# A change to a kernel

A Trainium2 kernel in raw Bass. Each change is traced through the code before it is run; then its result is given, and at the end why.

## The inputs

The reference program's inputs, by name, type and shape:

~~~text
x: float32 [8, 512, 256]
ctx_1024: float32 [8, 512, 256]
L0_xattn_w_proj: float32 [256, 256]
L0_xattn_b_proj: float32 [256]
L0_ffn_Wg: float32 [8, 256]
L0_ffn_W1: float32 [8, 682, 256]
L0_ffn_W2: float32 [8, 682, 256]
L0_ffn_W3: float32 [8, 256, 682]
~~~

## The kernel

This version passes the check below. Parts that the changes do not touch are left out, as marked.

~~~python
from contextlib import ExitStack
import concourse.bass as bass
from concourse import mybir
ALU = mybir.AluOpType
ACT = mybir.ActivationFunctionType
AX = mybir.AxisListType
F32 = mybir.dt.float32
F16 = mybir.dt.float16
I32 = mybir.dt.int32
U32 = mybir.dt.uint32
P = 128
B, T, W = 8, 512, 256
H, D = 16, 16
NT = T // P
PAIRS = H // 2
STACK = 3 * D
QROWS = STACK + 1
E, HID = 8, 682
FULL = HID // P
HC = FULL + 1
HALF = P // 2
UP = (2 * FULL + 1) * P
TOKENS = B * T
SLOTS = 256
SUB = SLOTS // P
FIRM_TILES = 2 * TOKENS // SLOTS
FFN_TILES = FIRM_TILES + E - 1
REGION = TOKENS + SLOTS
ROW = W + 2
WSCALE = 256.0
EPS = 1e-5
C_ID = 0
C_U = C_ID + P
C_LT = C_U + P
C_LE = C_LT + E * E
C_TRASH = C_LE + E * E
C_TOK = C_TRASH + SUB
C_REG = C_TOK + NT
C_CNT = C_REG + E
NCNT = TOKENS // SLOTS
C_K = C_CNT + NCNT
C_KS = C_K + FFN_TILES
C_E = C_KS + FFN_TILES
C_ROW = C_E + E
C_EPS = C_ROW + 1
C_POW = C_EPS + 1
C_ONE = C_POW + 1
NCONST = C_ONE + 1
def constants():
# ... lines 50 to 61 left out
    c[:, C_K:C_K + FFN_TILES] = np.arange(FFN_TILES)
    c[:, C_KS:C_KS + FFN_TILES] = SLOTS * np.arange(FFN_TILES) - E * REGION
    c[:, C_E:C_E + E] = e
    c[:, C_ROW] = p % 64 == STACK
    c[:, C_EPS] = EPS
    c[:, C_POW] = -0.5
    c[:, C_ONE] = 1.0
    return c
MISC = [
    (1, "max", 3, 0), (2, "heads", 2, -1), (5, "prefix", 0, -2), (8, "max", 0, 1), (9, "heads", 3, -1),
    (11, "turn", 0, -1), (12, "turn", 1, -1), (14, "project", 0, -1), (15, "project", 1, -1),
    (16, "max", 1, 1), (17, "heads", 0, 0), (20, "turn_q", 0, 2), (21, "turn_q", 1, 2),
    (23, "turn_z", 0, -1), (24, "turn_z", 1, -1), (25, "max", 2, 1), (26, "heads", 1, 0),
    (27, "logits", 0, -1), (29, "turn_l", 0, -1),
]
FIRST, LAST = -2, B + 1
LOOP = (2, B - 2)
def active(lag, it):
    return 0 <= it + lag < B
def misc_before(it):
    return sum(active(lag, i) for i in range(FIRST, it) for _, _, _, lag in MISC)
class Iteration:
    def __init__(self, it, kind):
        self.it, self.kind = it, kind
    def has(self, lag):
        return active(lag, self.kind)
    def par(self, lag=0):
        return (self.kind + lag) % 2
    def misc(self, half_slot):
        before = misc_before(self.kind)
        if not isinstance(self.it, int):
            before = misc_before(LOOP[0]) + len(MISC) * (self.it - LOOP[0])
        n, out = 0, []
        for s, name, i, lag in MISC:
            if active(lag, self.kind):
                if s == half_slot:
                    out.append((before + n, name, i, lag))
                n += 1
        return out
    def use(self, lag, name, i):
        n = [k for k, e in enumerate(MISC) if e[1] == name and e[2] == i and e[3] in (lag, lag + 1)][0]
        delta = lag - MISC[n][3]
        if isinstance(self.it, int):
            k = self.kind + delta
            return misc_before(k) + sum(active(e[3], k) for e in MISC[:n])
        assert delta == 0 or n > 2
        return misc_before(LOOP[0]) + len(MISC) * (self.it - LOOP[0] + delta) + n
def hold(eng, passed):
    eng.sem_inc(passed, 1)
def at(b):
    return slice(b, b + 1) if isinstance(b, int) else bass.ds(b, 1)
def iterations(eng, body, prepare=None):
    body(Iteration(FIRST, FIRST))
    if prepare:
        prepare()
    for it in range(FIRST + 1, LOOP[0]):
        body(Iteration(it, it))
    with eng.Fori(0, (LOOP[1] - LOOP[0]) // 2) as i:
        for par in range(2):
            body(Iteration(i * 2 + (LOOP[0] + par), LOOP[0] + par))
    for it in range(LOOP[1], LAST + 1):
        body(Iteration(it, it))
# ... lines 124 to 128 left out
        for par in range(2):
# ... lines 130 to 132 left out
        for par in range(2):
# ... lines 134 to 137 left out
    for step, ahead in steps:
        with eng.If(total > last - ahead):
            step(last, last // 2, last % 2, last)
def ge(eng, sem, value):
    if not isinstance(value, int) or value > 0:
        eng.wait_ge(sem, value)
def bank_of(i):
    return 1 if i == 63 else i % 3
def uses_back(i):
    return {0: 4, 1: 2, 2: 4, 63: 2}.get(i, 3)
class Chain:
    def __init__(self, sem, per):
        self.sem, self.per = sem, per
    def start(self, b):
        self.b, self.n = b, 0
    def step(self, ins):
        self.n += 1
        ins.then_inc(self.sem, 1)
    def wait(self, eng):
        eng.wait_ge(self.sem, self.b * self.per + self.n)
PREP_STAT, PREP_QN = NT * 2, NT * 3
K_PREP = PREP_QN
LN2_STAT, LN2_Z = NT * 2, NT * 3
K_LN2 = LN2_Z
K_ROUTE = 27
ROUTE_SEL, ROUTE_D = 8, 13
def build(nc, xq_l, x_l, v_l, kT_l, wp_l, bias, wg_l, w12_l, w3_l, const, out):
    ctx = ExitStack()
    with ctx:
        def sb(name, shape, dt=F32):
            return ctx.enter_context(nc.sbuf_tensor(name, shape, dt))
        def sem(name):
            return ctx.enter_context(nc.semaphore(name))
        q_dram = nc.dram_tensor("q_parts", (2, 2, PAIRS, QROWS, T), F16, kind="Internal").ap()
        k_dram = nc.dram_tensor("k_parts", (2, 2, PAIRS, STACK, T), F16, kind="Internal").ap()
        z_dram = nc.dram_tensor("slots", ((E + 1) * REGION, ROW), F32, kind="Internal").ap()
        w12_dram = nc.dram_tensor("w12_parts", (E, P, 2, 2, UP), F16, kind="Internal").ap()
        w3_dram = nc.dram_tensor("w3_parts", (E, P, 2, HC * W), F16, kind="Internal").ap()
# ... lines 176 to 189 left out
        def sa(name, shape, dt=F32):
            return att.enter_context(nc.sbuf_tensor(name, shape, dt))
# ... lines 192 to 194 left out
        q_stack = [sa(f"q_stack{i}", [P, H, T], F16) for i in range(2)]
        k_stack = [sa(f"k_stack{i}", [P, PAIRS, T], F16) for i in range(2)]
        v_ext = [sa(f"v_ext{i}", [P, NT, H, 32]) for i in range(2)]
        probs = [sa(f"probs{i}", [P, 4, NT, T]) for i in range(2)]
        heads = [sa(f"heads{i}", [P, T]) for i in range(2)]
# ... lines 200 to 205 left out
        mx = [sa(f"mx{i}", [P, NT, H]) for i in range(2)]
# ... lines 207 to 235 left out
        ps = ctx.enter_context(nc.psum_tensor("ps", [P, 8, T], F32))
        max_bank = [ps[:, i, :] for i in range(3)]
# ... lines 238 to 250 left out
        s_stk = [sem(f"s_stk{g}") for g in range(4)]
        s_mrow = [sem(f"s_mrow{g}") for g in range(4)]
        s_a = sem("s_a")
        s_red = sem("s_red")
# ... lines 255 to 260 left out
        s_mw, s_mr = sem("s_mw"), sem("s_mr")
# ... lines 262 to 276 left out
        s_held = [sem(f"s_held{i}") for i in range(4)]
# ... lines 278 to 291 left out
        def _(sp):
# ... lines 293 to 299 left out
            for r in range(2):
                for par in range(2):
                    sp.dma_start(q_dram[r, par, :, STACK, :], k_stack[0][0:PAIRS, 0, :]).then_inc(s_zq, 16)
            def load_stacks(it, lag, g):
                b, r = it.it + lag, it.par(lag)
                if it.kind + lag < 2 and g == 0:
                    sp.wait_ge(s_cst, 12 if it.kind + lag else 7)
                if g == 0:
                    sp.wait_ge(s_kd, (b + 1) * 96)
                    sp.wait_ge(s_qd, (b + 1) * 96)
                if it.kind + lag >= 2:
                    sp.wait_ge(s_b, (b - 2) * 64 + 16 * (g + 1))
                for par in range(2):
                    lo = 64 * par
                    sp.dma_start(k_stack[r][lo:lo + STACK, 2 * g:2 * g + 2, :],
                                 k_dram[r, par, 2 * g:2 * g + 2].rearrange("a r t -> r a t")).then_inc(s_stk[g], 16)
                    sp.dma_start(q_stack[r][lo:lo + QROWS, 4 * g + par:4 * g + 4:2, :],
                                 q_dram[r, par, 2 * g:2 * g + 2].rearrange("a r t -> r a t")).then_inc(s_stk[g], 16)
            def load_max(it, lag, g):
                b, r = it.it + lag, it.par(lag)
                sp.wait_ge(s_mr, it.use(lag, "max", g) + 1)
                for n in range(4):
                    par, pl = n // 2, n % 2
                    row = 64 * par + STACK
                    sp.dma_start(q_stack[r][row:row + 1, 4 * g + 2 * pl + par, :],
                                 max_row[g % 2][n:n + 1, :]).then_inc(s_mrow[g], 16)
            def body(it):
                if it.kind == 0:
                    sp.wait_ge(s_cst, 10)
                    sp.dma_start(out[TOKENS:TOKENS + SLOTS, :].rearrange("(s p) c -> p s c", p=P),
                                 fill[:, :, 0:W]).then_inc(s_pad, 16)
                    sp.dma_start(z_dram[E * REGION:E * REGION + SLOTS, :].rearrange("(s p) c -> p s c", p=P),
                                 fill[:, :, :]).then_inc(s_pad, 16)
                if it.has(2) and it.kind + 2 >= 1:
                    b = it.it + 2
                    sp.wait_ge(s_kl, b)
                    sp.wait_ge(s_ql, b)
                    sp.dma_start(x_in[:, :, :], xq_l[at(b)].squeeze(0)).then_inc(s_xin, 16)
                    sp.dma_start(kt_in[:, :, :], kT_l[at(b)].squeeze(0)).then_inc(s_kin, 16)
                if it.has(1):
                    b = it.it + 1
                    ge(sp, s_vx, b)
                    sp.dma_start(v_in[:, :, :], v_l[at(b)].squeeze(0)).then_inc(s_vin, 16)
                if it.has(-1):
                    b = it.it - 1
                    if it.kind - 1 >= 1:
                        sp.wait_ge(s_mr, it.use(-2, "project", 1) + 1)
                    sp.dma_start(x_res[:, :, :], x_l[at(b)].squeeze(0)).then_inc(s_xres_ld, 16)
                if it.has(1):
                    load_stacks(it, 1, 3)
                if it.has(0):
                    load_max(it, 0, 3)
                if it.has(2):
                    b, r = it.it + 2, it.par(2)
                    sp.wait_ge(s_kl, b + 1)
                    for j, part in enumerate((0, 1, 0)):
                        for par in range(2):
                            sp.dma_start(k_dram[r, par, :, j * D:(j + 1) * D, :],
                                         k16[part][:, par, :]).then_inc(s_kd, 16)
                if it.has(1):
                    load_max(it, 1, 0)
                    load_max(it, 1, 1)
                if it.has(-1):
                    b = it.it - 1
                    sp.wait_ge(s_mr, it.use(-1, "project", 1) + 1)
                    hold(sp, s_held[3])
                    if it.kind - 1 >= 1:
                        sp.wait_ge(s_x2st, b * 16)
                    sp.dma_start(out_v[at(b)].squeeze(0), x2[:, :, :]).then_inc(s_x2st, 16)
                if it.has(2):
                    b, r = it.it + 2, it.par(2)
                    sp.wait_ge(s_mr, it.use(2, "turn_q", 1) + 1)
                    if it.kind == FIRST:
                        sp.wait_ge(s_zq, 64)
                    for j, part in enumerate((0, 0, 1)):
                        for par in range(2):
                            sp.dma_start(q_dram[r, par, :, j * D:(j + 1) * D, :],
                                         qt16[part][:, par, :]).then_inc(s_qd, 16)
                    for g in range(3):
                        load_stacks(it, 2, g)
                if it.has(1):
                    load_max(it, 1, 2)
            iterations(sp, body)
            sp.wait_ge(s_x2st, 16 * B)
            sp.wait_ge(s_pad, 32)
        @block.gpsimd
        def _(pool):
            nc.gpsimd.memset(scale_w[:, :], WSCALE).then_inc(s_zero, 1)
            nc.gpsimd.memset(ones16[:, :], 1.0).then_inc(s_zero, 1)
            nc.gpsimd.memset(k_stack[0][:, :, :].bitcast(F32), 0.0).then_inc(s_zero, 1)
            pool.wait_ge(s_zero, 3)
            def prepare():
                nc.gpsimd.memset(k_stack[1][:, :, :].bitcast(F32), 0.0).then_inc(s_zero, 1)
                for i in range(2):
                    nc.gpsimd.memset(v_ext[i][:, :, :, :], 0.0).then_inc(s_zero, 1)
# ... lines 395 to 399 left out
            def inverse_root(agg, rs, done, b):
                nc.gpsimd.tensor_tensor(rs[:, :], agg[:, :, 1], con[:, C_EPS:C_EPS + 1].to_broadcast([P, NT]),
                                        ALU.add).then_inc(done, 1)
                pool.wait_ge(done, b * 2 + 1)
                nc.gpsimd.tensor_tensor(rs[:, :], rs[:, :], con[:, C_POW:C_POW + 1].to_broadcast([P, NT]),
                                        ALU.pow).then_inc(done, 1)
            def load_weights(n, e, c):
                size = UP if c < 2 else HC * W
                src = w12_l[at(e), c].squeeze(0) if c < 2 else w3_l[at(e)].squeeze(0)
                pool.dma_start(w_in[:, 0:size], src).then_inc(s_wld, 16)
# ... lines 410 to 426 left out
            def body(it):
                if it.has(-1):
                    b = it.it - 1
                    pool.wait_ge(s_xres_ld, (b + 1) * 16)
                    xb = x_res[:, :, :]
                    nc.gpsimd.tensor_tensor(xb, xb, bias_sb[:, :].unsqueeze(1).broadcast_to([P, NT, W]),
                                            ALU.add).then_inc(s_xres, 1)
                if it.has(1):
                    b, r = it.it + 1, it.par(1)
                    pool.wait_ge(s_vin, (b + 1) * 16)
                    if it.kind + 1 >= 2:
                        pool.wait_ge(s_pv, (b - 1) * 4)
                    v = v_in[:, :, :].rearrange("p i (h d) -> p i h d", h=H)
                    one = con[:, C_ONE:C_ONE + 1].unsqueeze(2).unsqueeze(3).broadcast_to([P, NT, H, D])
                    nc.gpsimd.tensor_tensor(v_ext[r][:, :, :, 0:D], v, one, ALU.mult).then_inc(s_vx, 1)
                if it.has(2):
                    pool.wait_ge(s_prep, (it.it + 2) * K_PREP + PREP_STAT)
                    inverse_root(mv, rstd, s_rstd, it.it + 2)
                if it.has(1):
                    split_weights(it.it + 1, 0, True)
                if it.has(2):
                    pool.wait_ge(s_kh, it.it + 3)
                    nc.gpsimd.tensor_tensor(k16[1][:, :, :], kt_in[:, :, :], k16[0][:, :, :],
                                            ALU.subtract).then_inc(s_kl, 1)
                if it.has(-2) and it.kind < LAST:
                    scatter(pool, it.it - 2)
                if it.has(2):
                    pool.wait_ge(s_qh, it.it + 3)
                    nc.gpsimd.tensor_tensor(q16[1][:, :, :], x_in[:, :, :], q16[0][:, :, :],
                                            ALU.subtract).then_inc(s_ql, 1)
                if it.has(-1):
                    pool.wait_ge(s_ln2, (it.it - 1) * K_LN2 + LN2_STAT)
                    inverse_root(mv2, rstd2, s_rstd2, it.it - 1)
                if it.has(1):
                    split_weights(it.it + 1, 1, True)
                if it.has(-1):
                    b = it.it - 1
                    pool.wait_ge(s_zh, b + 1)
                    nc.gpsimd.tensor_tensor(z_row[0][:, :, W // 2:W].bitcast(F16), x2[:, :, :],
                                            z_row[0][:, :, 0:W // 2].bitcast(F16), ALU.subtract).then_inc(s_zl, 1)
                    pool.wait_ge(s_zl, b + 1)
                    hold(pool, s_held[2])
                    nc.gpsimd.tensor_copy(z_row[1][:, :, 0:W], z_row[0][:, :, 0:W]).then_inc(s_zcp, 1)
                if it.has(1):
                    split_weights(it.it + 1, 2, it.kind + 1 < B - 1)
# ... lines 472 to 474 left out
        def _(act):
            act.wait_ge(s_con, 16)
            def high_weights(it, c):
                n = (it.it + 1) * 3 + c
                size = UP if c < 2 else HC * W
                act.wait_ge(s_wld, (n + 1) * 16)
                if it.kind + 1 >= 1 or c:
                    act.wait_ge(s_wst, n * 32)
                nc.scalar.activation(w_hi[:, 0:size], w_in[:, 0:size], ACT.Copy,
                                     scale=WSCALE).then_inc(s_whi, 1)
            def exponentials(it, s, k):
# ... lines 486 to 491 left out
                nc.scalar.activation(probs[g % 2][:, j, k, :], exp_bank[bank_of(i)], ACT.Exp,
                                     scale=0.25).then_inc(s_exp, 1)
            def misc(it, half_slot):
                for m, name, i, lag in it.misc(half_slot):
                    b = it.it + lag
                    if name not in ("max", "turn", "turn_q", "turn_z", "logits"):
                        continue
                    act.wait_ge(s_mw, m + 1)
                    if name == "max":
                        if (it.kind + lag) * 4 + i >= 2:
                            act.wait_ge(s_mrow[(i + 2) % 4], (b if i < 2 else b + 1) * 64)
                        nc.scalar.copy(max_row[i % 2][:, :], misc16[0:4, 0:T]).then_inc(s_mr, 1)
                    if name in ("turn", "turn_z"):
                        nc.scalar.copy(o_t[:, i, :], misc_bank).then_inc(s_mr, 1)
                    if name == "turn_q":
                        if it.kind + lag >= 1:
                            act.wait_ge(s_qd, b * 96)
                        nc.scalar.copy(qt16[i][:, :, :].rearrange("p a t -> p (a t)"), misc16).then_inc(s_mr, 1)
                    if name == "logits":
                        nc.scalar.copy(logit_t[:, :], misc_bank[0:E, :]).then_inc(s_mr, 1)
            def body(it):
                for s in range(H):
                    g, j = s // 4, s % 4
                    exponentials(it, s, 0)
                    exponentials(it, s, 1)
                    misc(it, 2 * s)
                    exponentials(it, s, 2)
                    if s in (3, 9, 14) and it.has(1):
                        high_weights(it, (3, 9, 14).index(s))
                    if s == 2 and it.has(-2):
                        act.wait_ge(s_route, (it.it - 2) * K_ROUTE + ROUTE_D)
                        nc.scalar.activation(ediff[:, :], diff[:, :], ACT.Exp).then_inc(s_ed, 1)
                    if s == 4 and it.has(2):
                        b = it.it + 2
                        act.wait_ge(s_kin, (b + 1) * 16)
                        if it.kind + 2 >= 1:
                            act.wait_ge(s_kd, b * 96)
                        nc.scalar.copy(k16[0][:, :, :], kt_in[:, :, :]).then_inc(s_kh, 1)
                    if s == 6 and it.has(2):
                        b = it.it + 2
                        act.wait_ge(s_prep, (b + 1) * K_PREP)
                        if it.kind + 2 >= 1:
                            act.wait_ge(s_mw, it.use(1, "turn_q", 1) + 1)
                        nc.scalar.copy(q16[0][:, :, :], x_in[:, :, :]).then_inc(s_qh, 1)
                    if s == 12 and it.has(-1):
                        b = it.it - 1
                        act.wait_ge(s_ln2, (b + 1) * K_LN2)
                        if it.kind - 1 >= 1:
                            act.wait_ge(s_sc, b * 128)
                        nc.scalar.copy(z_row[0][:, :, 0:W // 2].bitcast(F16), x2[:, :, :]).then_inc(s_zh, 1)
                    exponentials(it, s, 3)
                    misc(it, 2 * s + 1)
                    if j == 3 and (it.has(0) and g >= 1 or g == 0 and it.has(-1)):
                        q = it.it * 4 + g - 1
                        act.wait_ge(s_pv, q + 1)
                        if it.kind * 4 + g - 1 >= 2:
                            lag, i = ((-1, 1), (-1, 2), (-1, 3), (0, 0))[g]
                            act.wait_ge(s_mw, it.use(lag, "heads", i) + 1)
                        nc.scalar.copy(heads[(g - 1) % 2][:, :], pv_bank).then_inc(s_hd, 1)
            iterations(act, body)
        @block.vector
        def _(dve):
            nc.vector.memset(q_stack[0][:, :, :].bitcast(F32), 0.0).then_inc(s_cst, 1)
            dve.wait_ge(s_con, 16)
            nc.vector.tensor_copy(ident16[:, :], ident).then_inc(s_cst, 1)
# ... lines 557 to 560 left out
            def ones_rows(r):
                dve.wait_ge(s_zero, 3 + r)
                for par in range(2):
                    rows = slice(64 * par + 32, 64 * par + 64)
                    nc.vector.tensor_scalar(k_stack[r][rows, :, :], k_stack[r][rows, :, :], 0.0,
                                            con[rows, C_ROW:C_ROW + 1], ALU.mult, ALU.add).then_inc(s_cst, 1)
            def prepare():
                ones_rows(0)
                nc.vector.memset(q_stack[1][:, :, :].bitcast(F32), 0.0).then_inc(s_cst, 1)
                nc.vector.memset(fill[:, :, :], 0.0).then_inc(s_cst, 1)
                dve.wait_ge(s_cst, 9)
                nc.vector.tensor_copy(fill[:, :, W].bitcast(U32), con[:, C_TRASH:C_TRASH + SUB]).then_inc(s_cst, 1)
                ones_rows(1)
                dve.wait_ge(s_cst, 12)
            def take_max(it, s, i):
                if not it.has(1):
                    return
                n = (it.it + 1) * 64 + 4 * s + i
                dve.wait_ge(s_a, n + 1)
                nc.vector.tensor_reduce(mx[it.par(1)][:, i, s:s + 1], max_bank[bank_of(4 * s + i)], AX.X,
                                        ALU.max).then_inc(s_red, 1)
            def norm_step(chain, n, src, st, agg, rs):
                if n < NT:
                    chain.step(nc.vector.bn_stats(st[:, n, :], src[:, n, :]))
                elif n == NT:
                    chain.wait(dve)
                    hold(dve, s_held[0])
                    for i in range(NT):
                        chain.step(nc.vector.bn_aggr(agg[:, i, :], st[:, i, :]))
                else:
                    i = n - NT - 1
                    chain.step(nc.vector.tensor_scalar(src[:, i, :], src[:, i, :], agg[:, i, 0:1],
                                                       rs[:, i:i + 1], ALU.subtract, ALU.mult))
            def prep_step(it, n):
                if not it.has(2):
                    return
                b = it.it + 2
                if n == 0:
                    prep.start(b)
                    dve.wait_ge(s_xin, (b + 1) * 16)
                if n == NT + 1:
                    dve.wait_ge(s_rstd, (b + 1) * 2)
                norm_step(prep, n, x_in, stats, mv, rstd)
            def ln2_step(it, n):
                if not it.has(-1):
                    return
                b = it.it - 1
                if n == 0:
                    ln2.start(b)
                    dve.wait_ge(s_mr, it.use(-1, "project", 0) + 1)
                if n == 2:
                    dve.wait_ge(s_mr, it.use(-1, "project", 1) + 1)
                if n == NT + 1:
                    dve.wait_ge(s_rstd2, (b + 1) * 2)
                    dve.wait_ge(s_x2st, (b + 1) * 16)
                norm_step(ln2, n, x2, stats2, mv2, rstd2)
            def route_step(it, n):
                if not it.has(-2):
                    return
# ... lines 620 to 624 left out
                if n == 0:
                    route.start(b)
                    dve.wait_ge(s_mr, it.use(-2, "turn_l", 0) + 1)
                    of_j = logit[:, :, :].unsqueeze(2).broadcast_to([P, NT, E, E])
                    of_e = logit[:, :, :].unsqueeze(3).broadcast_to([P, NT, E, E])
# ... lines 630 to 677 left out
                if n == 17:
                    route.step(ts(tok[:, :], tok[:, :], float(T), None, ALU.add))
                    assert route.n == K_ROUTE, route.n
            def misc(it, half_slot):
                for m, name, i, lag in it.misc(half_slot):
                    b = it.it + lag
                    if name == "turn_l":
                        dve.wait_ge(s_mw, m + 1)
                        nc.vector.tensor_copy(logit[:, :, :].rearrange("p i e -> p (i e)"),
                                              misc_bank[:, 0:NT * E]).then_inc(s_mr, 1)
                    if name == "prefix":
                        dve.wait_ge(s_mw, m + 1)
                        route.step(nc.vector.tensor_tensor(
                            pos[:, :].rearrange("p (i e) -> p i e", e=E),
                            misc_bank[:, 0:NT * E].rearrange("p (i e) -> p i e", e=E),
                            run[:, :].unsqueeze(1).broadcast_to([P, NT, E]), ALU.add))
                        route.wait(dve)
                        nc.vector.tensor_tensor(run[:, :], run[:, :], misc_bank[:, NT * E:(NT + 1) * E],
                                                ALU.add).then_inc(s_mr, 1)
                        dve.wait_ge(s_mr, m + 1)
                    if name == "heads":
                        dve.wait_ge(s_mw, m + 1)
                        src = misc_bank.rearrange("p (i h c) -> p i h c", i=NT, h=4)
                        nc.vector.reciprocal(recip[:, :, :], src[:, :, :, D]).then_inc(s_rec, 1)
                        dve.wait_ge(s_rec, b * 4 + (i + 1))
                        nc.vector.tensor_tensor(
                            o_norm[:, :, 64 * i:64 * i + 64].rearrange("p i (h d) -> p i h d", h=4),
                            src[:, :, :, 0:D], recip[:, :, :].unsqueeze(3).broadcast_to([P, NT, 4, D]),
                            ALU.mult).then_inc(s_mr, 1)
                    if name == "project":
                        dve.wait_ge(s_mw, m + 1)
                        dve.wait_ge(s_xres, b + 1)
                        if it.kind + lag >= 1:
                            dve.wait_ge(s_x2st, b * 16)
                            dve.wait_ge(s_zl, b)
                        nc.vector.tensor_tensor(x2[:, 2 * i:2 * i + 2, :],
                                                misc_bank.rearrange("p (i c) -> p i c", i=2),
                                                x_res[:, 2 * i:2 * i + 2, :], ALU.add).then_inc(s_mr, 1)
            def body(it):
                for s in range(H):
                    g, j = s // 4, s % 4
                    for i in range(NT):
                        take_max(it, s, i)
                        n = NT * s + i
                        if n < 18:
                            route_step(it, n)
                        if 8 <= n < 8 + NT + 1:
                            prep_step(it, n - 8)
                        if 23 <= n < 23 + NT:
                            prep_step(it, n - 23 + NT + 1)
                        if 31 <= n < 31 + NT + 1:
                            ln2_step(it, n - 31)
                        if 41 <= n < 41 + NT:
                            ln2_step(it, n - 41 + NT + 1)
                        if i == 1:
                            misc(it, 2 * s)
                    if j == 3 and it.has(1):
                        b, r = it.it + 1, it.par(1)
                        dve.wait_ge(s_red, (b * 64) + 16 * (g + 1))
                        if (it.kind + 1) * 4 + g >= 1:
                            dve.wait_ge(s_mw, (it.use(0, "max", 3) if g == 0 else it.use(1, "max", g - 1)) + 1)
                        nc.vector.tensor_scalar(
                            neg_max[:, :, :].rearrange("p i (a b) -> p i a b", a=2),
                            mx[r][:, :, 4 * g:4 * g + 4].rearrange("p i (b a) -> p i a b", a=2),
                            -1.0, None, ALU.mult).then_inc(s_neg, 1)
                    misc(it, 2 * s + 1)
            iterations(dve, body, prepare)
        @block.tensor
        def _(pe):
            pe.wait_ge(s_cst, 2)
            def prepare():
                pe.wait_ge(s_cst, 7)
                pe.wait_ge(s_small, 48)
                pe.wait_ge(s_zero, 8)
            def scores_ts(it, s, i):
                if not it.has(1):
                    return
                b, r, m = it.it + 1, it.par(1), 4 * s + i
                if i == 0 and s % 4 == 0:
                    pe.wait_ge(s_stk[s // 4], (b + 1) * 64)
                if it.kind + 1 >= 1 or m >= 3:
                    pe.wait_ge(s_red, b * 64 + (m - uses_back(m) + 1))
                nc.tensor.matmul(max_bank[bank_of(m)], q_stack[r][:, s, i * P:(i + 1) * P],
                                 k_stack[r][:, s // 2, :], start=True, stop=True).then_inc(s_a, 1)
            def scores_st(it, s, k):
                if not it.has(0):
                    return
                b, r, m = it.it, it.par(), 4 * s + k
                if s % 4 == 0 and k == 0:
                    pe.wait_ge(s_mrow[s // 4], (b + 1) * 64)
                if it.kind >= 1 or m >= 3:
                    pe.wait_ge(s_exp, b * 64 + (m - uses_back(m) + 1))
                nc.tensor.matmul(exp_bank[bank_of(m)], k_stack[r][:, s // 2, k * P:(k + 1) * P],
                                 q_stack[r][:, s, :], start=True, stop=True).then_inc(s_b, 1)
            def weigh(it, g, j, n):
                if not (it.has(0) and g >= 1 or g == 0 and it.has(-1)):
                    return
                q = it.it * 4 + g - 1
                gq, r = (g - 1) % 4, it.par() if g else it.par(-1)
                if j == 0 and n == 0:
                    pe.wait_ge(s_exp, q * 16 + 16)
                    if it.kind * 4 + g - 1 >= 1:
                        pe.wait_ge(s_hd, q)
                    if gq == 0:
                        pe.wait_ge(s_vx, it.it + 1)
                mm = nc.tensor.matmul(pv_bank[32 * n:32 * n + 32, :], v_ext[r][:, j, 4 * gq + n, :],
                                      probs[gq % 2][:, n, j, :], start=(j == 0), stop=(j == NT - 1),
                                      tile_position=(0, 32 * n))
                if j == NT - 1 and n == 3:
                    mm.then_inc(s_pv, 1)
            def misc(it, half_slot):
                for m, name, i, lag in it.misc(half_slot):
                    b = it.it + lag
                    ge(pe, s_mr, m)
                    if name == "turn_l":
                        hold(pe, s_held[1])
                    if name == "max":
                        pe.wait_ge(s_neg, b * 4 + (i + 1))
                        for t in range(NT):
                            mm = nc.tensor.transpose(misc16[0:4, t * P:(t + 1) * P], neg_max[:, t, :], ident16[:, :])
                    if name == "heads":
                        pe.wait_ge(s_hd, b * 4 + (i + 1))
                        for t in range(NT):
                            mm = nc.tensor.transpose(misc_bank[:, t * P:(t + 1) * P],
                                                     heads[i % 2][:, t * P:(t + 1) * P], ident)
                    if name == "turn":
                        for t in range(NT):
                            mm = nc.tensor.transpose(misc_bank[:, t * P:(t + 1) * P],
                                                     o_norm[:, t, i * P:(i + 1) * P], ident)
                    if name == "project":
                        for t in range(2):
                            for k in range(2):
                                tt = 2 * i + t
                                mm = nc.tensor.matmul(misc_bank[:, t * W:(t + 1) * W],
                                                      o_t[:, k, tt * P:(tt + 1) * P], wp_sb[:, k, :],
                                                      start=(k == 0), stop=(k == 1))
                    if name == "turn_q":
                        pe.wait_ge(s_ql if i else s_qh, b + 1)
                        for a in range(2):
                            for t in range(NT):
                                mm = nc.tensor.transpose(misc16[:, a * T + t * P:a * T + (t + 1) * P],
                                                         q16[i][:, t, a * P:(a + 1) * P], ident16[:, :])
                    if name == "turn_z":
                        pe.wait_ge(s_ln2, b * K_LN2 + LN2_Z)
                        for t in range(NT):
                            mm = nc.tensor.transpose(misc_bank[:, t * P:(t + 1) * P],
                                                     x2[:, t, i * P:(i + 1) * P], ident)
                    if name == "logits":
                        for k in range(2):
                            mm = nc.tensor.matmul(misc_bank[0:E, :], wg_sb[:, k, :], o_t[:, k, :],
                                                  start=(k == 0), stop=(k == 1))
                    if name == "turn_l":
                        for t in range(NT):
                            mm = nc.tensor.transpose(misc_bank[:, t * E:(t + 1) * E],
                                                     logit_t[:, t * P:(t + 1) * P], ident[0:E, 0:E])
                    if name == "prefix":
                        pe.wait_ge(s_route, b * K_ROUTE + ROUTE_SEL)
                        nc.tensor.matmul(misc_bank[:, 0:NT * E], upper16[:, :], sel16[:, :], start=True,
                                         stop=False, skip_group_check=True)
                        for t in range(1, NT + 1):
                            for t0 in range(t):
                                mm = nc.tensor.matmul(misc_bank[:, t * E:(t + 1) * E], ones16[:, :],
                                                      sel16[:, t0 * E:(t0 + 1) * E], start=False,
                                                      stop=(t == NT and t0 == t - 1), skip_group_check=True)
                    mm.then_inc(s_mw, 1)
            def body(it):
                for s in range(H):
                    g, j = s // 4, s % 4
                    for k in range(NT):
                        scores_st(it, s, k)
                        scores_ts(it, s, k)
                        weigh(it, g, j, k)
                        if k % 2:
                            misc(it, 2 * s + k // 2)
            iterations(pe, body, prepare)
        attention.close()
        att.close()
        with ExitStack() as ffn:
            def sf(name, shape, dt=F32):
                return ffn.enter_context(nc.sbuf_tensor(name, shape, dt))
            cnt = sf("cnt", [P, E])
            cmp3 = sf("cmp3", [P, E, NCNT])
            n_tiles = sf("n_tiles", [P, E])
# ... lines 861 to 899 left out
            K_TAB = 20
            def tiles_in_use(eng):
                eng.wait_ge(s_tab, K_TAB)
                return eng.value_load(tot_tab[0:1, 0:1], min_val=FIRM_TILES, max_val=FFN_TILES)
# ... lines 904 to 907 left out
                def step(ins):
                    nonlocal n
                    n += 1
                    ins.then_inc(s_tab, 1)
                    dve.wait_ge(s_tab, n)
# ... lines 913 to 944 left out
                def body(k, half, par, least):
                    if least >= 2:
                        dve.wait_ge(f_add, (k - 1) * 32)
                    dve.wait_ge(f_z[par], half * 16 + 16)
                    nc.vector.tensor_copy(aim[par][:, :, :].bitcast(I32),
                                          z_in[par][:, :, W:W + 2].bitcast(I32)).then_inc(f_aim, 1)
                    for m in range(HC + 1):
                        if m < HC:
                            u, bank = k * HC + m, (m + 2 * par) % 4
                            dve.wait_ge(f_silu, u + 1)
                            if least * HC + m >= 2:
                                dve.wait_ge(f_hi, u - 1)
                                dve.wait_ge(f_lo, u - 1)
                            rows = slice(0, P) if m < FULL else upper
                            gated = ps[:, bank, W:2 * W] if m < FULL else ps[upper, bank, 0:W]
                            nc.vector.scalar_tensor_tensor(
                                out=hid[m % 2][rows, :], in0=gated, scalar=1.0 / WSCALE,
                                in1=silu[m % 2][rows, :], op0=ALU.mult, op1=ALU.mult).then_inc(f_hid, 1)
                        if m >= 1:
                            u = k * HC + (m - 1)
                            dve.wait_ge(f_hi, u + 1)
                            if m - 1 < FULL:
                                nc.vector.tensor_tensor(hid16[:, m - 1, 1, :], hid[(m - 1) % 2][:, :],
                                                        hid16[:, m - 1, 0, :], ALU.subtract).then_inc(f_lo, 1)
                            else:
                                nc.vector.tensor_tensor(tail16[top, :], hid[FULL % 2][upper, :],
                                                        tail16[upper, :], ALU.subtract).then_inc(f_lo, 1)
                    dve.wait_ge(f_aim, k + 1)
                    for t in range(SUB):
                        dve.wait_ge(f_down, k * SUB + (t + 1))
                        nc.vector.tensor_scalar(y[par][:, t, :], y_bank[t], aim[par][:, t, 1:2], None,
                                                ALU.mult).then_inc(f_y, 1)
# ... lines 977 to 979 left out
                def keep_turned(k, par, least):
                    act.wait_ge(f_turn, k + 1)
                    nc.scalar.copy(zt16[par][:, :, :, :].rearrange("p k a s -> p (k a s)"),
                                   turn16).then_inc(f_zt, 1)
                total = tiles_in_use(act)
                keep_turned(0, 0, 0)
                def body(k, half, par, least):
                    for m in range(HC + 1):
                        if m < HC:
                            u, bank = k * HC + m, (m + 2 * par) % 4
                            act.wait_ge(f_up, u + 1)
                            if least * HC + m >= 2:
                                act.wait_ge(f_hid, u - 1)
                            to, rows = (slice(0, P), slice(0, P)) if m < FULL else (upper, top)
                            nc.scalar.activation(silu[m % 2][to, :], ps[rows, bank, 0:W], ACT.Silu,
                                                 scale=1.0 / WSCALE).then_inc(f_silu, 1)
                        if m >= 1:
                            u = k * HC + (m - 1)
                            act.wait_ge(f_hid, u + 1)
                            if least >= 1:
                                act.wait_ge(f_down, k * SUB)
                            if m - 1 < FULL:
                                nc.scalar.copy(hid16[:, m - 1, 0, :], hid[(m - 1) % 2][:, :]).then_inc(f_hi, 1)
                            else:
                                nc.scalar.copy(tail16[upper, :], hid[FULL % 2][upper, :]).then_inc(f_hi, 1)
                    if least < FFN_TILES - 1:
                        keep_turned(k + 1, 1 - par, least + 1)
                ffn_tiles(act, total, (body, 0))
            @block2.tensor
            def _(pe):
                def turn(k, half, par, least):
                    pe.wait_ge(f_z[par], half * 16 + 16)
                    if least >= 1:
                        pe.wait_ge(f_zt, k)
                    rows = z_in[par][:, :, 0:W].bitcast(F16).rearrange("p s (a k c) -> p s a k c", a=2, k=2)
                    for kk in range(2):
# ... lines 1016 to 1022 left out
                def body(k, half, par, least):
                    pe.wait_ge(f_zt, k + 1)
                    pe.wait_ge(f_w[par], half * 32 + 32)
                    z16, w = zt16[par], w12[par]
                    for m in range(HC):
                        u, bank = k * HC + m, (m + 2 * par) % 4
                        if least * HC + m >= 4:
                            pe.wait_ge(f_hid, u - 3)
                        for c in range(2 if m < FULL else 1):
                            dst = ps[:, bank, c * W:(c + 1) * W]
                            chunk = c * FULL + m if m < FULL else 2 * FULL
                            cols = slice(chunk * P, (chunk + 1) * P)
                            for kk in range(2):
                                nc.tensor.matmul(dst, w[:, kk, 1, cols], z16[:, kk, 0, :],
                                                 start=(kk == 0), stop=False)
                                nc.tensor.matmul(dst, w[:, kk, 0, cols], z16[:, kk, 1, :],
                                                 start=False, stop=False)
                                mm = nc.tensor.matmul(dst, w[:, kk, 0, cols], z16[:, kk, 0, :],
                                                      start=False, stop=(kk == 1))
                        mm.then_inc(f_up, 1)
                    if least < FFN_TILES - 1:
                        turn(k + 1, half + par, 1 - par, least + 1)
                    if least >= 1:
                        pe.wait_ge(f_y, k * SUB)
                    for m in range(HC):
                        pe.wait_ge(f_lo, k * HC + (m + 1))
                        for t in range(SUB):
                            slots = slice(t * P, (t + 1) * P)
                            if m < FULL:
                                h = [hid16[:, m, a, slots] for a in range(2)]
                                nc.tensor.matmul(y_bank[t], h[1], w3[par][:, 0, m, :], start=(m == 0), stop=False)
                                nc.tensor.matmul(y_bank[t], h[0], w3[par][:, 1, m, :], start=False, stop=False)
                                nc.tensor.matmul(y_bank[t], h[0], w3[par][:, 0, m, :], start=False, stop=False)
                            else:
                                nc.tensor.matmul(y_bank[t], tail16[:, slots], w3[par][:, 1, m, :],
                                                 start=False, stop=False)
                                nc.tensor.matmul(y_bank[t], tail16[:, slots], w3[par][:, 0, m, :],
                                                 start=False, stop=True).then_inc(f_down, 1)
                ffn_tiles(pe, total, (body, 0))
            @block2.sync
# ... lines 1063 to 1093 left out
                def load_later(k, half, par, least):
                    if least >= 1:
                        load_expert(k, half, par, least)
# ... lines 1097 to 1101 left out
                def body(k, half, par, least):
                    for t in range(SUB):
                        pool.wait_ge(f_y, k * SUB + (t + 1))
                        if least or t:
                            pool.wait_ge(f_add, (k * SUB + t) * 16)
                        hold(pool, s_held[2])
                        nc.gpsimd.indirect_dma_start(
                            out=out, out_offset=bass.IndirectOffsetOnAxis(ap=aim[par][:, t, 0:1].bitcast(U32), axis=0),
                            in_=y[par][:, t, :], in_offset=None, compute_op=ALU.add).then_inc(f_add, 16)
# ... lines 1111 to 1113 left out
def kernel(x, ctx_1024, L0_xattn_w_proj, L0_xattn_b_proj, L0_ffn_Wg, L0_ffn_W1, L0_ffn_W2, L0_ffn_W3):
# ... lines 1115 to 1117 left out
    def tiles(a):
        return np.ascontiguousarray(np.asarray(a).reshape(B, NT, P, W).transpose(0, 2, 1, 3))
# ... lines 1120 to 1141 left out
    d = {k: nc.dram_tensor(f"in_{k}", v.shape, F32, kind="ExternalInput").ap() for k, v in arrays.items()}
    out = nc.dram_tensor("out", (TOKENS + SLOTS, W), F32, kind="ExternalOutput").ap()
# ... lines 1144 to 1148 left out
~~~

## The check

Each version is built for the chip and then run in the instruction-level simulator with its race detector on. The run must end, and the outputs must be finite and agree with the reference within bounds. A version can fail by a data race, a semaphore race, a deadlock, NaN or inf, wrong values, a read of memory that it has not written, or a refusal by the build. The simulator fills memory that was never written with NaN and refuses most reads of bytes that still belong to an earlier tile.

## Change 1, to the kernel above

~~~diff
--- before.py
+++ after.py
@@ -68,12 +68,9 @@
     c[:, C_ONE] = 1.0
     return c
 MISC = [
-    (1, "max", 3, 0), (2, "heads", 2, -1), (5, "prefix", 0, -2), (8, "max", 0, 1), (9, "heads", 3, -1),
-    (11, "turn", 0, -1), (12, "turn", 1, -1), (14, "project", 0, -1), (15, "project", 1, -1),
-    (16, "max", 1, 1), (17, "heads", 0, 0), (20, "turn_q", 0, 2), (21, "turn_q", 1, 2),
-    (23, "turn_z", 0, -1), (24, "turn_z", 1, -1), (25, "max", 2, 1), (26, "heads", 1, 0),
-    (27, "logits", 0, -1), (29, "turn_l", 0, -1),
+    (1, 'max', 1, 0), (2, 'heads', 2, -1), (5, 'prefix', 0, -2), (8, 'max', 2, 0), (9, 'heads', 3, -1), (12, 'turn', 0, -1), (13, 'turn', 1, -1), (14, 'project', 0, -1), (15, 'project', 1, -1), (16, 'max', 3, 0), (17, 'heads', 0, 0), (20, 'turn_q', 0, 2), (21, 'turn_q', 1, 2), (23, 'turn_z', 0, -1), (24, 'turn_z', 1, -1), (25, 'max', 0, 1), (26, 'heads', 1, 0), (28, 'logits', 0, -1), (30, 'turn_l', 0, -1),
 ]
+LEAD = H // 2
 FIRST, LAST = -2, B + 1
 LOOP = (2, B - 2)
 def active(lag, it):
@@ -83,6 +80,8 @@
 class Iteration:
     def __init__(self, it, kind):
         self.it, self.kind = it, kind
+    def ahead(self, s):
+        return (s + LEAD) // H, (s + LEAD) % H
     def has(self, lag):
         return active(lag, self.kind)
     def par(self, lag=0):
@@ -307,7 +306,10 @@
                 if g == 0:
                     sp.wait_ge(s_kd, (b + 1) * 96)
                     sp.wait_ge(s_qd, (b + 1) * 96)
+                if it.kind + lag >= 1:
+                    sp.wait_ge(s_a, (b - 1) * 64 + (16 * g + 1))
                 if it.kind + lag >= 2:
+                    hold(sp, s_held[3])
                     sp.wait_ge(s_b, (b - 2) * 64 + 16 * (g + 1))
                 for par in range(2):
                     lo = 64 * par
@@ -345,10 +347,8 @@
                     if it.kind - 1 >= 1:
                         sp.wait_ge(s_mr, it.use(-2, "project", 1) + 1)
                     sp.dma_start(x_res[:, :, :], x_l[at(b)].squeeze(0)).then_inc(s_xres_ld, 16)
-                if it.has(1):
-                    load_stacks(it, 1, 3)
                 if it.has(0):
-                    load_max(it, 0, 3)
+                    load_max(it, 0, 1)
                 if it.has(2):
                     b, r = it.it + 2, it.par(2)
                     sp.wait_ge(s_kl, b + 1)
@@ -356,9 +356,12 @@
                         for par in range(2):
                             sp.dma_start(k_dram[r, par, :, j * D:(j + 1) * D, :],
                                          k16[part][:, par, :]).then_inc(s_kd, 16)
+                if it.has(0):
+                    load_max(it, 0, 2)
+                    load_max(it, 0, 3)
                 if it.has(1):
-                    load_max(it, 1, 0)
-                    load_max(it, 1, 1)
+                    load_stacks(it, 1, 2)
+                    load_stacks(it, 1, 3)
                 if it.has(-1):
                     b = it.it - 1
                     sp.wait_ge(s_mr, it.use(-1, "project", 1) + 1)
@@ -375,10 +378,11 @@
                         for par in range(2):
                             sp.dma_start(q_dram[r, par, :, j * D:(j + 1) * D, :],
                                          qt16[part][:, par, :]).then_inc(s_qd, 16)
-                    for g in range(3):
-                        load_stacks(it, 2, g)
+                    load_stacks(it, 2, 0)
                 if it.has(1):
-                    load_max(it, 1, 2)
+                    load_max(it, 1, 0)
+                if it.has(2):
+                    load_stacks(it, 2, 1)
             iterations(sp, body)
             sp.wait_ge(s_x2st, 16 * B)
             sp.wait_ge(s_pad, 32)
@@ -573,11 +577,12 @@
                 ones_rows(1)
                 dve.wait_ge(s_cst, 12)
             def take_max(it, s, i):
-                if not it.has(1):
+                lag, h = it.ahead(s)
+                if not it.has(lag):
                     return
-                n = (it.it + 1) * 64 + 4 * s + i
+                n = (it.it + lag) * 64 + 4 * h + i
                 dve.wait_ge(s_a, n + 1)
-                nc.vector.tensor_reduce(mx[it.par(1)][:, i, s:s + 1], max_bank[bank_of(4 * s + i)], AX.X,
+                nc.vector.tensor_reduce(mx[it.par(lag)][:, i, h:h + 1], max_bank[bank_of(4 * h + i)], AX.X,
                                         ALU.max).then_inc(s_red, 1)
             def norm_step(chain, n, src, st, agg, rs):
                 if n < NT:
@@ -713,32 +718,38 @@
                         nc.vector.tensor_tensor(x2[:, 2 * i:2 * i + 2, :],
                                                 misc_bank.rearrange("p (i c) -> p i c", i=2),
                                                 x_res[:, 2 * i:2 * i + 2, :], ALU.add).then_inc(s_mr, 1)
+            def small_step(it, n):
+                if n < 18 + 0:
+                    route_step(it, n)
+                if 8 <= n < 8 + NT + 1:
+                    prep_step(it, n - 8)
+                if 23 <= n < 23 + NT:
+                    prep_step(it, n - 23 + NT + 1)
+                if 31 <= n < 31 + NT + 1:
+                    ln2_step(it, n - 31)
+                if 41 <= n < 41 + NT:
+                    ln2_step(it, n - 41 + NT + 1)
             def body(it):
                 for s in range(H):
                     g, j = s // 4, s % 4
-                    for i in range(NT):
-                        take_max(it, s, i)
-                        n = NT * s + i
-                        if n < 18:
-                            route_step(it, n)
-                        if 8 <= n < 8 + NT + 1:
-                            prep_step(it, n - 8)
-                        if 23 <= n < 23 + NT:
-                            prep_step(it, n - 23 + NT + 1)
-                        if 31 <= n < 31 + NT + 1:
-                            ln2_step(it, n - 31)
-                        if 41 <= n < 41 + NT:
-                            ln2_step(it, n - 41 + NT + 1)
-                        if i == 1:
-                            misc(it, 2 * s)
-                    if j == 3 and it.has(1):
-                        b, r = it.it + 1, it.par(1)
-                        dve.wait_ge(s_red, (b * 64) + 16 * (g + 1))
-                        if (it.kind + 1) * 4 + g >= 1:
-                            dve.wait_ge(s_mw, (it.use(0, "max", 3) if g == 0 else it.use(1, "max", g - 1)) + 1)
+                    take_max(it, s, 0)
+                    small_step(it, NT * s + 0)
+                    take_max(it, s, 1)
+                    small_step(it, NT * s + 1)
+                    misc(it, 2 * s)
+                    take_max(it, s, 2)
+                    small_step(it, NT * s + 2)
+                    take_max(it, s, 3)
+                    small_step(it, NT * s + 3)
+                    lag, h = it.ahead(s)
+                    if j == 3 and it.has(lag):
+                        b, r, q = it.it + lag, it.par(lag), h // 4
+                        dve.wait_ge(s_red, b * 64 + 16 * (q + 1))
+                        if (it.kind + lag) * 4 + q >= 1:
+                            dve.wait_ge(s_mw, (it.use(lag, "max", q - 1) if q else it.use(lag - 1, "max", 3)) + 1)
                         nc.vector.tensor_scalar(
                             neg_max[:, :, :].rearrange("p i (a b) -> p i a b", a=2),
-                            mx[r][:, :, 4 * g:4 * g + 4].rearrange("p i (b a) -> p i a b", a=2),
+                            mx[r][:, :, 4 * q:4 * q + 4].rearrange("p i (b a) -> p i a b", a=2),
                             -1.0, None, ALU.mult).then_inc(s_neg, 1)
                     misc(it, 2 * s + 1)
             iterations(dve, body, prepare)
@@ -750,15 +761,16 @@
                 pe.wait_ge(s_small, 48)
                 pe.wait_ge(s_zero, 8)
             def scores_ts(it, s, i):
-                if not it.has(1):
+                lag, h = it.ahead(s)
+                if not it.has(lag):
                     return
-                b, r, m = it.it + 1, it.par(1), 4 * s + i
-                if i == 0 and s % 4 == 0:
-                    pe.wait_ge(s_stk[s // 4], (b + 1) * 64)
-                if it.kind + 1 >= 1 or m >= 3:
+                b, r, m = it.it + lag, it.par(lag), 4 * h + i
+                if i == 0 and h % 4 == 0:
+                    pe.wait_ge(s_stk[h // 4], (b + 1) * 64)
+                if it.kind + lag >= 1 or m >= 3:
                     pe.wait_ge(s_red, b * 64 + (m - uses_back(m) + 1))
-                nc.tensor.matmul(max_bank[bank_of(m)], q_stack[r][:, s, i * P:(i + 1) * P],
-                                 k_stack[r][:, s // 2, :], start=True, stop=True).then_inc(s_a, 1)
+                nc.tensor.matmul(max_bank[bank_of(m)], q_stack[r][:, h, i * P:(i + 1) * P],
+                                 k_stack[r][:, h // 2, :], start=True, stop=True).then_inc(s_a, 1)
             def scores_st(it, s, k):
                 if not it.has(0):
                     return
@@ -843,12 +855,20 @@
             def body(it):
                 for s in range(H):
                     g, j = s // 4, s % 4
-                    for k in range(NT):
-                        scores_st(it, s, k)
-                        scores_ts(it, s, k)
-                        weigh(it, g, j, k)
-                        if k % 2:
-                            misc(it, 2 * s + k // 2)
+                    scores_st(it, s, 0)
+                    scores_ts(it, s, 0)
+                    weigh(it, g, j, 0)
+                    scores_st(it, s, 1)
+                    scores_ts(it, s, 1)
+                    weigh(it, g, j, 1)
+                    misc(it, 2 * s)
+                    scores_st(it, s, 2)
+                    scores_ts(it, s, 2)
+                    weigh(it, g, j, 2)
+                    scores_st(it, s, 3)
+                    scores_ts(it, s, 3)
+                    weigh(it, g, j, 3)
+                    misc(it, 2 * s + 1)
             iterations(pe, body, prepare)
         attention.close()
         att.close()
~~~

### Trace

1. Hunks in order.
- MISC: max entries become (1,max 1,lag 0), (8,max 2,0), (16,max 3,0), (25,max 0,1); `turn` moves to 12, 13, `logits` to 28, `turn_l` to 30. `LEAD = 8`.
- `ahead(s)`: s 0..7 gives lag 0, head s+8; s 8..15 gives lag 1, head s-8.
- `load_stacks`: a new wait on `s_a`, and a `hold` on `s_held[3]`.
- SP body: `load_max` and `load_stacks` are reordered; buffers `q_stack`, `k_stack`, `max_row`.
- DVE: `take_max`, `small_step`, `neg_max`; buffers `mx`, `neg_max`, semaphores `s_red`, `s_neg`.
- PE: `scores_ts` shifted half a batch later; the body is unrolled.

2. Does the MISC arithmetic survive? There are still 19 entries, and `misc_before` counts by lag. In the loop (kinds 2 and 3) all lags are active. `use(0,"max",1)` finds index 0 with delta 0, so `assert delta == 0 or n > 2` holds; max 2 and max 3 at lag 0 and max 0 at lag 1 also give delta 0. The DVE form `use(lag - 1, "max", 3)` with q = 0, lag = 1 becomes `use(0,"max",3)`, delta 0. The other delta -1 uses (turn_q, heads 1, project, turn_l) have indices well above 2. All indices resolve.

3. Order of the score stream. At it = -1, s < 8 needs batch -1 and returns; s = 8..15 does heads 0..7 of batch 0. At it = 0, s = 0..7 does heads 8..15 of batch 0, then heads 0..7 of batch 1. At it = 7, s >= 8 wants batch 8 and returns. So m still runs 0..63 per batch and the counts of `s_a` and `s_red` stay monotone. PE waits `s_red, b * 64 + (m - uses_back(m) + 1)` and DVE reduces with `n = (it.it + lag) * 64 + 4 * h + i`; both use the same `bank_of`. No bank is overwritten early.

4. Unrolled bodies. PE emits misc(2s) after k = 1 and misc(2s+1) after k = 3, as the old `if k % 2` did. DVE emits misc(2s) after i = 1 and its small step. `n < 18 + 0` is 18. These are the same order.

5. Does each negated maximum come before its transpose? DVE makes q = 2 at s = 3 (slot 7 side), used at slot 8; q = 3 at s = 7 before misc(15), used at slot 16; q = 0 at s = 11, used at slot 25; q = 1 at s = 15, used at slot 1 of the next iteration. PE waits `s_neg, b * 4 + (i + 1)`, where b is it for max 1..3 and it+1 for max 0. The overwrite of `neg_max` waits on `s_mw` for the previous group: max 1 for q = 2, max 2 for q = 3, max 3 for q = 0, max 0 for q = 1. Each is earlier in PE's stream, so neither a cycle nor a lost read appears.

6. Max rows in `q_stack`. `scores_st` waits on `s_mrow[s // 4]` at s = 0, 4, 8, 12. The producers are slot 25 of the previous iteration and slots 1, 8, 16 of this one. ACT writes `max_row[i % 2]` only after `s_mrow[(i + 2) % 4]`: max 1 of batch b waits on group 3 of b-1, issued in iteration b-1; max 0 waits on group 2 of b-1. Can a later batch's increment meet an earlier wait on `s_mrow`? `load_max` first waits for its group's `s_mr`; slot 25 comes after PE's s = 0 wait, slot 8 of the next batch after s = 8 of the previous one. No mixing.

7. Is `s_stk` still free of mixing? PE's wait for batch b-1 group g now comes late: groups 2 and 3 are waited on at s = 0 and s = 4 of iteration b-1. The new `sp.wait_ge(s_a, (b - 1) * 64 + (16 * g + 1))` needs the matmul of head 4g, token tile 0, which PE issues after that `s_stk` wait. So batch b's increments follow the wait. For it = 2, batch 3 group 2 this is `s_a` >= 2*64+33, the matmul at s = 0 of it 2. Closed by that line.

8. Overwrite of `q_stack` and `k_stack`. Batch b uses the buffers of b-2, and `sp.wait_ge(s_b, (b - 2) * 64 + 16 * (g + 1))` is kept. At iteration it, `load_stacks(it, 2, 1)` needs `s_b` it*64+32, head 7 of batch it, reached by s = 7. The maximum pass of those heads ran earlier on PE, and the Trainium skill's TensorE page states that matmuls complete in program order. The stacks are therefore free.

9. Does a `k_dram` write race with a late stack load? Writing batch it+2 overwrites batch it's slot r, whose groups 2 and 3 were loaded by DMAs issued in iteration it-1. Sharing an SP queue is not relied on as an order here: the Trainium skill's DMA page says to rely on the full semaphore count. SP waits `s_kl, b + 1`; Pool waits on `s_kh` first; ACT issues `s_kh` at s = 4, after misc slot 8. That slot waits on `s_mw`, and PE reaches slot 8 only after `scores_ts(it, 4, 0)`, head 12, which waits `s_stk[3]` >= (it+1)*64. Group 2 was waited on at s = 0. The chain covers all four DMAs of each group, with little slack. The q parts are written later still. At it < 0 nothing is overwritten.

10. Does SP deadlock, being in order? For it = 0: `load_max(it, 0, 1)` needs slot 1, while PE needs `s_mrow[1]` only at s = 4. The `s_kl` wait needs ACT at s = 4, which that DMA has already released. `load_max` 2 (slot 8) is needed at s = 8, `load_max` 3 (slot 16) at s = 12. The loads of groups 2 and 3 for batch it+1 need `s_a` from s = 0 and s = 4 and are used in the next iteration. `out_v` needs slot 15; DVE's wait `s_x2st` at n = 41 (s = 10) therefore clears after slot 16. `load_stacks(it, 2, 0)` needs head 0 of batch it+1, at s = 8, whose stacks came in iteration it-1. `load_max(it, 1, 0)` needs slot 25 and is used at s = 0 of the next iteration. No cycle is seen.

11. First trips. At it = -2, the group 0 load of batch 0 waits on `s_cst` 7, which DVE's `prepare` gives after body(-2); group 1 follows on SP, behind that wait. At it = -1 groups 2 and 3 of batch 0 load with no reuse wait (kind + lag = 0), then batch 1 group 0 waits on `s_cst` 12 and `s_a` >= 1, met at s = 8. PE's head 0 needs `s_stk[0]` = 64 from it = -2. The start does not block.

12. Moved `turn`, `logits`, `turn_l`. Turns at 12 and 13 follow heads 3 at 9. ACT's q copy at s = 6 waits for all of `s_prep`, whose last step is DVE n = 26 (s = 6, i = 2); PE's `scores_ts(6, 2)` needs only turn 0 issued, not turn 1's copy. Project at 14 then waits for turn 1 at the end of s = 6. `turn_l` at 30 precedes the next route step. No cycle.

13. `hold(sp, s_held[3])` only adds 1; SP is its only printed user and no printed wait names it. `exponentials`, `route_step`, `scatter` and `split_weights` are partly left out; the ordering in step 9 does not need them.

14. No fault was found. The riskiest new access is the `k_dram` overwrite against the later stack loads, closed by `act.wait_ge(s_mw, m + 1)` at slot 8 behind `pe.wait_ge(s_stk[h // 4], (b + 1) * 64)`. The forecast is a pass, with some remaining risk of an unforeseen wait cycle.

Verdict before the run: it passes the check (chance of passing: 85 in 100).

### Result

The version passed the check.

## Why change 1 passed

A near version failed with a semaphore race:

~~~text
SemaphoreRace: SP (I-123) increments semaphore 116:s_stk1 from 64 to 80 and is not ordered after PE (I-7886)'s wait for it >= 64, which can be met by SP (I-86) (incremented it to 32), SP (I-87) (incremented it to 48), SP (I-88) (incremented it to 64) and also by SP (I-87) (incremented it to 48), SP (I-88) (incremented it to 64) and this update: on hardware the wait may pass after either.
~~~

From that version to this one:

~~~diff
--- before.py
+++ after.py
@@ -307,5 +307,8 @@
                     sp.wait_ge(s_kd, (b + 1) * 96)
                     sp.wait_ge(s_qd, (b + 1) * 96)
+                if it.kind + lag >= 1:
+                    sp.wait_ge(s_a, (b - 1) * 64 + (16 * g + 1))
                 if it.kind + lag >= 2:
+                    hold(sp, s_held[3])
                     sp.wait_ge(s_b, (b - 2) * 64 + 16 * (g + 1))
                 for par in range(2):
@@ -345,6 +348,4 @@
                         sp.wait_ge(s_mr, it.use(-2, "project", 1) + 1)
                     sp.dma_start(x_res[:, :, :], x_l[at(b)].squeeze(0)).then_inc(s_xres_ld, 16)
-                if it.has(1):
-                    load_stacks(it, 1, 3)
                 if it.has(0):
                     load_max(it, 0, 1)
@@ -359,4 +360,7 @@
                     load_max(it, 0, 2)
                     load_max(it, 0, 3)
+                if it.has(1):
+                    load_stacks(it, 1, 2)
+                    load_stacks(it, 1, 3)
                 if it.has(-1):
                     b = it.it - 1
@@ -375,8 +379,9 @@
                             sp.dma_start(q_dram[r, par, :, j * D:(j + 1) * D, :],
                                          qt16[part][:, par, :]).then_inc(s_qd, 16)
-                    for g in range(3):
-                        load_stacks(it, 2, g)
+                    load_stacks(it, 2, 0)
                 if it.has(1):
                     load_max(it, 1, 0)
+                if it.has(2):
+                    load_stacks(it, 2, 1)
             iterations(sp, body)
             sp.wait_ge(s_x2st, 16 * B)
~~~

The weak place is `s_stk[g]`: all batches share it, and PE now waits for batch b-1's groups later than before.

In the near version, at it = -1, `for g in range(3): load_stacks(it, 2, g)` starts batch 1 group 1 after the wait on `turn_q` 1 (slot 21, s = 10). PE reaches batch 0's head 4, with its wait `s_stk[1]` >= 64, only at s = 12. So the 64 to 80 increment (I-123) is ordered neither after PE's wait (I-7886) nor after I-86's increment, which that wait counts. As the message says, 64 could then be met with I-86's part missing. The Trainium skill's DMA page gives the same rule: DMAs in flight on one semaphore can fill an earlier wait's count.

Now `sp.wait_ge(s_a, (b - 1) * 64 + (16 * g + 1))` is `s_a` >= 17 for b = 1, g = 1, the matmul PE issues after that wait. Moving group 1 behind `load_max(it, 1, 0)` (slot 25, s = 12, after the head 4 matmul) orders this pair as well; neither edit was run alone.

In the kernel before the change, PE did head 4 of batch 0 at s = 4 of it = -1, so the slot 21 wait already stood behind it.

On a chip. No chip run of this version is shown, and a pass in the simulator leaves that open.

The trace in hindsight. The forecast was right. Step 7 decided it: it asked whether batch b's `s_stk` increments can meet the wait for b-1 and closed it with the new `s_a` wait. Its sample recounts: 2*64+33 = 161, head 8's first matmul, at s = 0 of iteration 2. Step 14 instead named the `k_dram` overwrite as riskiest; the near run points to step 7's place, though the chain in step 9 also holds. The pass settles the wait-cycle doubt for this check only. Step 11's `s_cst` count of 7 rests partly on left-out lines, as `wait_ge(s_cst, 9)` fits.

To carry over. When a consumer's wait on a semaphore shared by successive batches of DMAs moves later, check that the next batch's first DMA is issued only after something the consumer does past that wait, or after all the increments that the wait counts.
